# A Pool memset of a small scratch tensor after each indirect scatter of expert output rows

A Trainium2 kernel in raw Bass, reviewed for correctness before it was run.

## The reference

~~~python
import numpy as np
import jax
import jax.numpy as jnp
def _softmax(x, axis=-1):
    return jax.nn.softmax(x, axis=axis)
def _gelu(x):
    return jax.nn.gelu(x, approximate=True)
def _silu(x):
    return jax.nn.silu(x)
def _sigmoid(x):
    return jax.nn.sigmoid(x)
def _layernorm(x, axis=-1, eps=1e-05):
    m = jnp.mean(x, axis=axis, keepdims=True)
    v = jnp.var(x, axis=axis, keepdims=True)
    return (x - m) / jnp.sqrt(v + eps)
def _scatter_add(tgt, idx, src, axis=0):
    return tgt.at[idx].add(src)
def _segment_sum(src, seg, n):
    return jax.ops.segment_sum(src, seg, n)
kernel_name = 'mk_xattn_ffn_d1_seqx_r8_e67ccd'
def setup_inputs(seed: int=0):
    np.random.seed(seed)
    _w = jnp.asarray
    def _rec_inputs():
        import jax
        import jax.numpy as jnp
        _rk = jax.random.key(seed)
        x = 6.313e-05 + 0.9998 * jax.random.normal(jax.random.fold_in(_rk, 1), (4, 512, 128), jnp.float32)
        _lenS = 512 - jax.random.randint(jax.random.fold_in(_rk, 7), (4,), 0, max(1, 512 // 4) + 1, jnp.int32)
        _lenS2 = 77 - jax.random.randint(jax.random.fold_in(_rk, 8), (4,), 0, max(1, 77 // 4) + 1, jnp.int32)
        _ctx_1024P = jax.random.normal(jax.random.fold_in(_rk, 11), (4, 16, 128), jnp.float32)
        _ctx_1024c = jax.random.dirichlet(jax.random.fold_in(_rk, 511), 0.3 * jnp.ones((16,), jnp.float32), (4, 77))
        _ctx_1024t = jnp.einsum('bsk,bkd->bsd', _ctx_1024c, _ctx_1024P)
        _ctx_1024t = _ctx_1024t * jax.lax.rsqrt(jnp.mean(jnp.square(_ctx_1024t)) + 1e-12) * 0.953939
        ctx_1024 = -0.000214406 + 1.00034 * (_ctx_1024t + 0.3 * jax.random.normal(jax.random.fold_in(_rk, 611), (4, 77, 128), jnp.float32))
        return (x, ctx_1024)
    x, ctx_1024 = _rec_inputs()
    def _L0_xattn_setup():
        import jax, jax.numpy as jnp
        import numpy as np
        from jax import lax
        BIG = jnp.float32(1e+30)
        def _pairwise_euclidean(a, b):
            aa = jnp.sum(a * a, axis=-1)[:, None]
            bb = jnp.sum(b * b, axis=-1)[None, :]
            ab = a @ b.T
            return jnp.sqrt(jnp.maximum(aa + bb - 2.0 * ab, 0.0))
        def _dtw_cost(D):
            row0 = jnp.cumsum(D[0])
            def row_step(prev_row, d_row):
                first = d_row[0] + prev_row[0]
                def col_step(left, inp):
                    d_ij, up, diag = inp
                    r = d_ij + jnp.minimum(jnp.minimum(up, left), diag)
                    return (r, r)
                _, rest = lax.scan(col_step, first, (d_row[1:], prev_row[1:], prev_row[:-1]))
                row = jnp.concatenate([first[None], rest])
                return (row, row)
            _, rows = lax.scan(row_step, row0, D[1:])
            return jnp.concatenate([row0[None], rows], axis=0)
        def _backtrack(R, T1, T2):
            L = T1 + T2 - 1
            def step(carry, _):
                i, j, done = carry
                valid = jnp.logical_not(done)
                cd = jnp.where((i > 0) & (j > 0), R[jnp.maximum(i - 1, 0), jnp.maximum(j - 1, 0)], BIG)
                cu = jnp.where(i > 0, R[jnp.maximum(i - 1, 0), j], BIG)
                cl = jnp.where(j > 0, R[i, jnp.maximum(j - 1, 0)], BIG)
                choice = jnp.argmin(jnp.stack([cd, cu, cl]))
                ni = jnp.where(choice <= 1, i - 1, i)
                nj = jnp.where((choice == 0) | (choice == 2), j - 1, j)
                at_origin = (i == 0) & (j == 0)
                ni = jnp.where(at_origin, 0, ni)
                nj = jnp.where(at_origin, 0, nj)
                return ((ni, nj, done | at_origin), (i, j, valid))
            init = (jnp.int32(T1 - 1), jnp.int32(T2 - 1), jnp.bool_(False))
            _, (i_idx, j_idx, valid) = lax.scan(step, init, None, length=L)
            return (i_idx, j_idx, valid)
        def _align_one(small, large):
            T_small, d = small.shape
            T_large = large.shape[0]
            D = _pairwise_euclidean(small, large)
            R = _dtw_cost(D)
            i_idx, j_idx, valid = _backtrack(R, T_small, T_large)
            contrib = small[i_idx] * valid[:, None].astype(small.dtype)
            expanded = jnp.zeros((T_large, d), dtype=small.dtype).at[j_idx].add(contrib)
            return expanded
        key = jax.random.key(seed)
        k1, k2 = jax.random.split(key)
        teacher = jax.random.normal(k1, (16, 50, 128), dtype=jnp.float32)
        student = jax.random.normal(k2, (16, 75, 128), dtype=jnp.float32)
        return {'teacher_features': teacher, 'student_features': student}
    _L0_xattn_all = _L0_xattn_setup()
    _L0_xattn_in = {k: v for k, v in _L0_xattn_all.items() if k in ()}
    del _L0_xattn_all
    def _L0_ffn_setup():
        import jax, jax.numpy as jnp
        import numpy as np
        H = 128
        I = 4 * H
        E = 8
        K = 2
        B, S = (2, 128)
        STD = 0.02 / np.sqrt(H)
        key = jax.random.key(seed)
        ks = jax.random.split(key, 8)
        x = jax.random.normal(ks[0], (B, S, H), dtype=jnp.float32)
        gate_w = jax.random.normal(ks[1], (H, E), dtype=jnp.float32) * STD
        bias = jnp.zeros((E,), dtype=jnp.float32)
        up_w = jax.random.normal(ks[2], (E, H, I), dtype=jnp.float32) * STD
        up_b = jnp.zeros((E, I), dtype=jnp.float32)
        down_w = jax.random.normal(ks[3], (E, I, H), dtype=jnp.float32) * STD
        down_b = jnp.zeros((E, H), dtype=jnp.float32)
        sw_up = jax.random.normal(ks[4], (H, I), dtype=jnp.float32) * STD
        sb_up = jnp.zeros((I,), dtype=jnp.float32)
        sw_down = jax.random.normal(ks[5], (I, H), dtype=jnp.float32) * STD
        sb_down = jnp.zeros((H,), dtype=jnp.float32)
        return {'x': x, 'gate_w': gate_w, 'bias': bias, 'up_w': up_w, 'up_b': up_b, 'down_w': down_w, 'down_b': down_b, 'sw_up': sw_up, 'sb_up': sb_up, 'sw_down': sw_down, 'sb_down': sb_down}
    _L0_ffn_all = _L0_ffn_setup()
    _L0_ffn_in = {k: v for k, v in _L0_ffn_all.items() if k in ('gate_w', 'bias', 'up_w', 'up_b', 'down_w', 'down_b', 'sw_up', 'sb_up', 'sw_down', 'sb_down')}
    del _L0_ffn_all
    return {'x': x, 'ctx_1024': ctx_1024, 'L0_ffn_gate_w': _L0_ffn_in['gate_w'], 'L0_ffn_bias': _L0_ffn_in['bias'], 'L0_ffn_up_w': _L0_ffn_in['up_w'], 'L0_ffn_up_b': _L0_ffn_in['up_b'], 'L0_ffn_down_w': _L0_ffn_in['down_w'], 'L0_ffn_down_b': _L0_ffn_in['down_b'], 'L0_ffn_sw_up': _L0_ffn_in['sw_up'], 'L0_ffn_sb_up': _L0_ffn_in['sb_up'], 'L0_ffn_sw_down': _L0_ffn_in['sw_down'], 'L0_ffn_sb_down': _L0_ffn_in['sb_down']}
def reference(x, ctx_1024, L0_ffn_gate_w, L0_ffn_bias, L0_ffn_up_w, L0_ffn_up_b, L0_ffn_down_w, L0_ffn_down_b, L0_ffn_sw_up, L0_ffn_sb_up, L0_ffn_sw_down, L0_ffn_sb_down):
    import jax
    import jax.numpy as jnp
    def _L0_xattn_ref(teacher_features, student_features):
        import jax, jax.numpy as jnp
        import numpy as np
        from jax import lax
        BIG = jnp.float32(1e+30)
        def _pairwise_euclidean(a, b):
            aa = jnp.sum(a * a, axis=-1)[:, None]
            bb = jnp.sum(b * b, axis=-1)[None, :]
            ab = a @ b.T
            return jnp.sqrt(jnp.maximum(aa + bb - 2.0 * ab, 0.0))
        def _dtw_cost(D):
            row0 = jnp.cumsum(D[0])
            def row_step(prev_row, d_row):
                first = d_row[0] + prev_row[0]
                def col_step(left, inp):
                    d_ij, up, diag = inp
                    r = d_ij + jnp.minimum(jnp.minimum(up, left), diag)
                    return (r, r)
                _, rest = lax.scan(col_step, first, (d_row[1:], prev_row[1:], prev_row[:-1]))
                row = jnp.concatenate([first[None], rest])
                return (row, row)
            _, rows = lax.scan(row_step, row0, D[1:])
            return jnp.concatenate([row0[None], rows], axis=0)
        def _backtrack(R, T1, T2):
            L = T1 + T2 - 1
            def step(carry, _):
                i, j, done = carry
                valid = jnp.logical_not(done)
                cd = jnp.where((i > 0) & (j > 0), R[jnp.maximum(i - 1, 0), jnp.maximum(j - 1, 0)], BIG)
                cu = jnp.where(i > 0, R[jnp.maximum(i - 1, 0), j], BIG)
                cl = jnp.where(j > 0, R[i, jnp.maximum(j - 1, 0)], BIG)
                choice = jnp.argmin(jnp.stack([cd, cu, cl]))
                ni = jnp.where(choice <= 1, i - 1, i)
                nj = jnp.where((choice == 0) | (choice == 2), j - 1, j)
                at_origin = (i == 0) & (j == 0)
                ni = jnp.where(at_origin, 0, ni)
                nj = jnp.where(at_origin, 0, nj)
                return ((ni, nj, done | at_origin), (i, j, valid))
            init = (jnp.int32(T1 - 1), jnp.int32(T2 - 1), jnp.bool_(False))
            _, (i_idx, j_idx, valid) = lax.scan(step, init, None, length=L)
            return (i_idx, j_idx, valid)
        def _align_one(small, large):
            T_small, d = small.shape
            T_large = large.shape[0]
            D = _pairwise_euclidean(small, large)
            R = _dtw_cost(D)
            i_idx, j_idx, valid = _backtrack(R, T_small, T_large)
            contrib = small[i_idx] * valid[:, None].astype(small.dtype)
            expanded = jnp.zeros((T_large, d), dtype=small.dtype).at[j_idx].add(contrib)
            return expanded
        return jax.vmap(_align_one)(teacher_features, student_features)
    def _L0_ffn_ref(x, gate_w, bias, up_w, up_b, down_w, down_b, sw_up, sb_up, sw_down, sb_down):
        import jax, jax.numpy as jnp
        import numpy as np
        H = 128
        I = 4 * H
        E = 8
        K = 2
        B, S = (2, 128)
        STD = 0.02 / np.sqrt(H)
        b, s, h = x.shape
        xf = x.reshape(-1, h)
        T = xf.shape[0]
        scores = jax.nn.sigmoid(xf @ gate_w + bias)
        top_scores, top_idx = jax.lax.top_k(scores, K)
        top_scores = top_scores / (jnp.sum(top_scores, axis=-1, keepdims=True) + 1e-06)
        w = jnp.zeros((T, E), dtype=xf.dtype).at[jnp.arange(T)[:, None], top_idx].add(top_scores)
        up = jnp.einsum('th,ehi->tei', xf, up_w) + up_b
        hact = jax.nn.gelu(up, approximate=False)
        eo = jnp.einsum('tei,eih->teh', hact, down_w) + down_b
        combined = jnp.einsum('teh,te->th', eo * 0.1, w)
        shared = (jax.nn.gelu(xf @ sw_up + sb_up, approximate=False) @ sw_down + sb_down) * 0.1
        out = (shared + combined).reshape(b, s, h)
        out = out / (jnp.max(jnp.abs(out), axis=-1, keepdims=True) + 1e-06)
        return out
    x = x + _L0_xattn_ref(ctx_1024, _layernorm(x, axis=-1))
    x = x + _L0_ffn_ref(_layernorm(x, axis=-1), L0_ffn_gate_w, L0_ffn_bias, L0_ffn_up_w, L0_ffn_up_b, L0_ffn_down_w, L0_ffn_down_b, L0_ffn_sw_up, L0_ffn_sb_up, L0_ffn_sw_down, L0_ffn_sb_down)
    return x
_drawn_inputs = setup_inputs
def setup_inputs(seed=0):
    import zlib
    import numpy as np
    out = dict(_drawn_inputs(seed))
    spreads = {'L0_ffn_bias': (0.0, 0.1),
     'L0_ffn_up_b': (0.0, 0.8),
     'L0_ffn_down_b': (0.0, 0.1),
     'L0_ffn_sb_up': (0.0, 0.8),
     'L0_ffn_sb_down': (0.0, 0.1)}
    factors = {'L0_ffn_up_w': 8.0, 'L0_ffn_down_w': 8.0, 'L0_ffn_sw_up': 8.0, 'L0_ffn_sw_down': 8.0}
    for name, (base, spread) in spreads.items():
        noise = np.random.default_rng([zlib.crc32(name.encode()), seed]).standard_normal(out[name].shape)
        drawn = base * np.exp(spread * noise) if base else spread * noise
        out[name] = jnp.asarray(drawn.astype(out[name].dtype))
    for name, factor in factors.items():
        out[name] = (out[name] * factor).astype(out[name].dtype)
    return out
~~~

## The kernel before

This version passed the check below.

Parts that the change does not touch are left out, as marked.

~~~python
from contextlib import ExitStack
import concourse.bass as bass
from concourse import mybir
F32 = mybir.dt.float32
F16 = mybir.dt.float16
BF16 = mybir.dt.bfloat16
U32 = mybir.dt.uint32
ALU = mybir.AluOpType
ACT = mybir.ActivationFunctionType
AX_X = mybir.AxisListType.X
P = 128
B, S, H = 4, 512, 128
SMALL = 77
TILES = B * S // P
TPB = S // P
BLOCKS = 16
W = S // BLOCKS
STEPS = SMALL + BLOCKS - 1
LANES = B * BLOCKS
DIST_BOUNDS = 0, 4, 16, 40, STEPS
PAIRS = 2 * (W + 1)
SHIP_BOUNDS = 0, 40, 62, 86, STEPS
PER = 3
QS = -(-(SMALL + 1) // PER)
ABOVE = PER * QS - SMALL
GROUP = 32
READ_BOUNDS = 0, *((s - BLOCKS + ABOVE + 1) // PER for s in SHIP_BOUNDS[2:-1]), QS
LOW = 4 * S
LAG = 14
TERMS = 3
PAD = BLOCKS - 1
PITCH = B * S
DRAM_ROWS = SMALL + 2 * PAD + (B - 1) * BLOCKS
CHOICE_PITCH = 2 * PITCH
D_PIECES = 11
BIG = 1e30
EPS = 1e-5
E, TOP = 8, 2
I = 4 * H
NCH = I // P
SLOTS = 2
Y_SLOTS = 4
HALVES = 2
ET = 2 * P
PARTS = ET // P
TILES_EACH = B * S // ET
CAPACITY = B * S + ET
PAD_ROW = E * CAPACITY
POOL_PATH = B - 1
ROW_HOMES = 10
ROUTED = (0, TPB), (TPB, TILES)
EXPERT_TILES = (TOP * B * S + E * (ET - 1)) // ET
EARLY_BATCHES = B - 1
FULL_FIRST = -(-(TOP * EARLY_BATCHES * S - E * (ET - 1)) // ET)
WHOLE_TILES = (TOP * B * S + E * (P - 1)) // P // PARTS
HALF_TILES = EXPERT_TILES - WHOLE_TILES
HALF_AT = 10, 14, 18, 22
WSCALE = 256.0
OUT_SCALE = 0.1
def build(nc, x, ctx_in, gate_w, gate_b, up_w, up_b, down_w, down_b, sw_up, sb_up, sw_down, sb_down, out):
    with ExitStack() as stack:
        def sb(name, shape, dt=F32):
            return stack.enter_context(nc.sbuf_tensor(name, shape, dt))
        def sem(name):
            return stack.enter_context(nc.semaphore(name))
        banks = [stack.enter_context(nc.psum_tensor(f"bank{i}", [P, 512], F32)) for i in range(8)]
# ... lines 67 to 107 left out
        on_path = dist[:, 0:2, :].rearrange("p b s -> p (b s)").bitcast(BF16).rearrange("p (b s) -> p b s", s=S)
        held = dist[:, 2:4, :].rearrange("p b s -> p (b s)").bitcast(F16).rearrange("p (b s) -> p b s", s=S)
        x2 = sb("x2", [P, TILES, H])
        padding = sb("padding", [P, PARTS, H + 2])
        def piece(n):
            return arena_d[:, n * I:(n + 1) * I] if n < D_PIECES else arena_g[:, (n - D_PIECES) * I:(n - D_PIECES + 1) * I]
        exits = arena_b[:, 0:PER * S].bitcast(F16).rearrange("p (k s) -> p k s", k=PER)
        def halves(arena, first, n=1):
            return arena[:, first * S // 2:(first + n) * S // 2].bitcast(F16)
        targets = [halves(arena_b, 2 * PER + k) for k in range(PER)]
        stays = [halves(arena_c, k) for k in range(PER)]
        lowered = [halves(arena_c, PER + k) for k in range(PER)]
        below = halves(arena_c, 2 * PER)
        reach = [halves(arena_a, k) for k in range(PER * (PER - 1) // 2)]
        met_at = sb("met_at", [P, QS, PER], F16)
        met_own = sb("met_own", [P, PER, QS])
        met_sum = sb("met_sum", [P, PER])
        met_batch = sb("met_batch", [P, PER, B], F16)
        bounds = sb("bounds", [SMALL, 2, B])
        columns = sb("columns", [P, S], F16)
        own_q = sb("own_q", [P, B, QS], F16)
        own_row = sb("own_row", [P, B, SMALL + 6], F16)
        of_batch = sb("of_batch", [P, B], F16)
        ctx_terms = sb("ctx_terms", [SMALL, TERMS, B, H], BF16)
        minus_small = sb("minus_small", [SMALL, SMALL], BF16)
        up_hi = sb("up_hi", [P, (E + 1) * I], F16)
        up_lo = sb("up_lo", [P, (E + 1) * I], F16)
        down_hi = sb("down_hi", [P, (E + 1) * I], F16)
        down_lo = sb("down_lo", [P, (E + 1) * I], F16)
        gate_ld = sb("gate_ld", [P, E])
        gate_hi = sb("gate_hi", [P, E], F16)
        gate_lo = sb("gate_lo", [P, E], F16)
        gate_b_sb = sb("gate_b_sb", [P, E])
        bias_ld = sb("bias_ld", [(E + 1) * NCH, P])
        up_bias = sb("up_bias", [P, E + 1, NCH])
        tile_bias = sb("tile_bias", [P, EXPERT_TILES, NCH])
        shared_b = sb("shared_b", [P, 1])
        gatesT = sb("gatesT", [P, TILES * E])
        same_token = sb("same_token", [P, TILES, E])
        logits = sb("logits", [P, TILES, E])
        score = sb("score", [P, TILES, E])
        score2 = sb("score2", [P, TILES, E])
        top = sb("top", [P, TOP, TILES])
        is_top = sb("is_top", [P, TILES, E])
        met = sb("met", [P, TILES, E])
        pick = sb("pick", [P, TOP, TILES, E])
        picked = sb("picked", [P, TILES, E], F16)
        denom = sb("denom", [P, TILES])
        part = sb("part", [P, TOP, TILES, E])
        gates = sb("gates", [P, TILES, E])
        not_earlier = sb("not_earlier", [P, P], F16)
        ones16 = sb("ones16", [P, P], F16)
        carry_on = [sb(f"carry_on{i}", [P, E, t1 - t0]) for i, (t0, t1) in enumerate(ROUTED)]
        first_row = sb("first_row", [P, len(ROUTED) + 1, E])
        thresholds = sb("thresholds", [P, E, TILES_EACH])
        tile_no = sb("tile_no", [P, EXPERT_TILES])
        running = [sb(f"running{i}", [P, E, t1 - t0]) for i, (t0, t1) in enumerate(ROUTED)]
        offset = [sb(f"offset{i}", [P, E, t1 - t0]) for i, (t0, t1) in enumerate(ROUTED)]
        exceeds = sb("exceeds", [P, E, TILES_EACH])
        full = sb("full", [P, E, TILES_EACH])
        full_upto = sb("full_upto", [P, E, TILES_EACH])
        rest_upto = sb("rest_upto", [P, E, TILES_EACH])
        ones_each = sb("ones_each", [P, E * TILES_EACH])
        turn_of = sb("turn_of", [P, E, TILES_EACH])
        past_half = sb("past_half", [P, E, TILES_EACH])
        half_only = sb("half_only", [P, E, TILES_EACH])
        half_upto = sb("half_upto", [P, E, TILES_EACH])
        half_turn = sb("half_turn", [P, E, TILES_EACH])
        row_from_pad = sb("row_from_pad", [P, E, TILES_EACH])
        column_of = sb("column_of", [P, E, TILES_EACH])
        own_turn = sb("own_turn", [P, 1])
        early_full = sb("early_full", [P, E])
        found = sb("found", [P, E * TILES_EACH])
        found2 = sb("found2", [P, E * TILES_EACH])
        place = sb("place", [P, TILES, E])
        slot = sb("slot", [P, TOP, TILES], U32)
        end_row = sb("end_row", [1, E], U32)
        tile_row_f = sb("tile_row_f", [EXPERT_TILES, 1])
        tile_row = sb("tile_row", [EXPERT_TILES, 1], U32)
        tile_column = sb("tile_column", [EXPERT_TILES, 1], U32)
        of_expert = sb("of_expert", [P, EXPERT_TILES, E])
        biased = sb("biased", [P, EXPERT_TILES, E])
        yT_hi = arena_a[:, 0:TILES * P // 2].bitcast(F16)
        yT_lo = arena_a[:, TILES * P // 2:TILES * P].bitcast(F16)
        by_token = arena_b[:, 0:TILES * H], arena_c[:, 0:TILES * H]
        accT = arena_d[:, 0:B * S]
        bias_of_tile = arena_a[:, 0:TILES * H]
        at_turn = arena_c[:, TILES * (H + 2):TILES * (H + 2) + EXPERT_TILES * TILES_EACH]
        def within(arena, start, shape, dt=F32):
            n = 1
            for m in shape:
                n *= m
            n = n // 2 if dt == F16 else n
            view = arena[:, start:start + n]
            view = view.bitcast(F16) if dt == F16 else view
            names = " ".join("abc"[:len(shape)])
            sizes = dict(zip("abc", shape))
            return view.rearrange(f"p ({names}) -> p {names}", **sizes), start + n
        x_flat = x_sb[:].rearrange("p n d -> p (n d)")
        result, at = within(x_flat, 0, (B, TPB, H))
        hid, at = within(arena_f, 0, (SLOTS, HALVES, I * PARTS // HALVES))
        hid_hi, at = within(arena_d, TILES * H, (SLOTS, HALVES, I * PARTS // HALVES), F16)
        shared_hi = [within(arena_b, b * NCH * S // 2, (NCH, S), F16)[0] for b in range(B - 1)]
        shared_hi.append(within(arena_f, STEPS * PAIRS - NCH * S // 2, (NCH, S), F16)[0])
        y_row, at = within(arena_d, at, (Y_SLOTS, PARTS, H))
        S_LAST = at
        xT, at = within(arena_a, TILES * P, (SLOTS, HALVES * ET), F16)
        x_row, at = within(arena_f, B * S, (ROW_HOMES, PARTS * (H + 2)))
        x_row = x_row.rearrange("p k (n d) -> p k n d", n=PARTS)
        hid_lo, at = within(arena_g, 0, (SLOTS, HALVES, I * PARTS // HALVES), F16)
        shared_g, at = within(arena_g, at, (2, S))
        shared_lo = []
        for b in range(B - 1):
            half, at = within(arena_g, at, (NCH, S), F16)
            shared_lo.append(half)
        shared_lo.append(within(arena_d, S_LAST, (NCH, S), F16)[0])
        row_and_place2, at = within(arena_c, 0, (TILES, H + 2))
        weight = row_and_place[:, :, H + 1], row_and_place2[:, :, H + 1]
        peak = sb("peak", [P, B, TPB])
        peak_eps = sb("peak_eps", [P, B, TPB])
        inv_peak = sb("inv_peak", [P, B, TPB])
        dist_dram = nc.dram_tensor("dist_dram", (DRAM_ROWS, PITCH), F32, kind="Internal")
        choice_dram = nc.dram_tensor("choice_dram", (DRAM_ROWS, CHOICE_PITCH), F16, kind="Internal")
        sorted_dram = nc.dram_tensor("sorted_dram", (PAD_ROW + ET, H + 2), F32, kind="Internal")
        expert_dram = nc.dram_tensor("expert_dram", (TOP * B * S, H), F32, kind="Internal")
        x_in = [sem(f"x_in{b}") for b in range(B)]
        ctx_ld = sem("ctx_ld")
        small_ld = sem("small_ld")
        stage_ld = [sem(f"stage_ld{e}") for e in range(E + 1)]
        const_ready = sem("const_ready")
        pads_ready = sem("pads_ready")
        big_ready = sem("big_ready")
        ffn_const_ready = sem("ffn_const_ready")
        pool_step = sem("pool_step")
        stats_ready = sem("stats_ready")
        var_ready = sem("var_ready")
        sd_ready = sem("sd_ready")
        rstd_ready = sem("rstd_ready")
        y_ready = sem("y_ready")
        yT_in_psum = sem("yT_in_psum")
        yT_ready = sem("yT_ready")
        ctxT_in_psum = sem("ctxT_in_psum")
        ctxT_ready = sem("ctxT_ready")
        aa_ready = sem("aa_ready")
        d2_in_psum = sem("d2_in_psum")
        d2_ready = sem("d2_ready")
        dist_ready = sem("dist_ready")
        pad_out = sem("pad_out")
        dist_out = sem("dist_out")
        dsk_in = [sem(f"dsk_in{k}") for k in range(len(DIST_BOUNDS) - 1)]
        lanes_ready = sem("lanes_ready")
        inputs_ready = sem("inputs_ready")
        cost_ready = sem("cost_ready")
        rows_cleared = sem("rows_cleared")
        above_out = sem("above_out")
        walk_const_ready = sem("walk_const_ready")
        terms_ready = sem("terms_ready")
        term_in_psum = sem("term_in_psum")
        x_in_psum = sem("x_in_psum")
        stays_ready = sem("stays_ready")
        lowered_ready = sem("lowered_ready")
        table_step = sem("table_step")
        whole_exits_ready = sem("whole_exits_ready")
        part_exits_ready = sem("part_exits_ready")
        walked_by_act = sem("walked_by_act")
        walked_by_pool = sem("walked_by_pool")
        walked_by_pe = sem("walked_by_pe")
        met_step = sem("met_step")
        met_ready = sem("met_ready")
        bounds_in_psum = sem("bounds_in_psum")
        bounds_ready = sem("bounds_ready")
        held_ready = sem("held_ready")
        on_path_ready = sem("on_path_ready")
        compared = sem("compared")
        choice_out = [sem(f"choice_out{k}") for k in range(len(SHIP_BOUNDS) - 1)]
        rows_in = sem("rows_in")
        added_in_psum = sem("added_in_psum")
        x2_ready = sem("x2_ready")
        scaled_ready = sem("scaled_ready")
        split_const_ready = sem("split_const_ready")
        rest_in_psum = sem("rest_in_psum")
        halves_hi = sem("halves_hi")
        halves_lo = sem("halves_lo")
        small_hi = sem("small_hi")
        biasT_in_psum = sem("biasT_in_psum")
        up_bias_ready = sem("up_bias_ready")
        tile_bias_ready = sem("tile_bias_ready")
        weights_ready = sem("weights_ready")
        stats2_ready = sem("stats2_ready")
        var2_ready = sem("var2_ready")
        sd2_ready = sem("sd2_ready")
        rstd2_ready = sem("rstd2_ready")
        shift_ready = sem("shift_ready")
        y2_ready = sem("y2_ready")
        y2T_in_psum = sem("y2T_in_psum")
        y2T_hi_ready = sem("y2T_hi_ready")
        y2T_lo_ready = sem("y2T_lo_ready")
        logits_in_psum = sem("logits_in_psum")
        logits_ready = sem("logits_ready")
        score_ready = sem("score_ready")
        route = sem("route")
        aside_ready = sem("aside_ready")
        picked_ready = sem("picked_ready")
        ranks_in_psum = sem("ranks_in_psum")
        gates_ready = sem("gates_ready")
        gatesT_in_psum = sem("gatesT_in_psum")
        gatesT_ready = sem("gatesT_ready")
        bias_cleared = sem("bias_cleared")
        bias_in = sem("bias_in")
        slots_ready = sem("slots_ready")
        ends_ready = sem("ends_ready")
        table_ready = sem("table_ready")
        pads_out = sem("pads_out")
        early_scattered = sem("early_scattered")
        late_scattered = sem("late_scattered")
        row_hi_ready = sem("row_hi_ready")
        row_lo_by_pool = sem("row_lo_by_pool")
        second_places = sem("second_places")
        second_in = [sem(f"second_in{b}") for b in range(B)]
        pool_held = sem("pool_held")
        path_by_pool = sem("path_by_pool")
        x_row_in = [sem(f"x_row_in{k}") for k in range(ROW_HOMES)]
        xT_in_psum = sem("xT_in_psum")
        xT_by_dve = sem("xT_by_dve")
        xT_by_act = sem("xT_by_act")
        up_done = sem("up_done")
        gelu_done = sem("gelu_done")
        hid_hi_ready = sem("hid_hi_ready")
        hid_ready = sem("hid_ready")
        y_done = sem("y_done")
        y_row_ready = sem("y_row_ready")
        y_row_out = [sem(f"y_row_out{k}") for k in range(Y_SLOTS)]
        s_up_done = sem("s_up_done")
        s_gelu_done = sem("s_gelu_done")
        s_hi_ready = sem("s_hi_ready")
        s_hi_by_dve = sem("s_hi_by_dve")
        s_hid_ready = sem("s_hid_ready")
        s_down_done = sem("s_down_done")
        accT_ready = sem("accT_ready")
        total_in_psum = sem("total_in_psum")
        by_token_in = [sem(f"by_token_in{b}") for b in range(B)]
# ... lines 349 to 355 left out
        UP_BANK = 0
        XT_BANKS = 4, 7
        S_DOWN_BANKS = 2, 3
        S_UP_BANKS = 0, 1, 6, 7
        GATES_BANK = 4
        RANK_BANKS = 4, 5
        Y_BANKS = 5, 6
        SPLIT_BANKS = 5, 6
        WALK_BANK = 4
        WARM = 18
        SPARE_BANK = 4
        TERM_BANKS = 7, 4
        BOUNDS_BANK = 7
# ... lines 369 to 538 left out
            pool.wait_ge(pool_step, 3)
            pool.affine_select(out=own_q[:], in_=own_q[:], compare_op=ALU.not_equal, fill=1.0, base=0,
                               pattern=[[-GROUP, B], [-1, QS]], channel_multiplier=1)
            pool.affine_select(out=own_row[:], in_=own_row[:], compare_op=ALU.not_equal, fill=1.0, base=2,
                               pattern=[[-PER * GROUP, B], [-1, SMALL + 6]], channel_multiplier=PER)
            pool.affine_select(out=of_batch[:], in_=of_batch[:], compare_op=ALU.is_ge, fill=0.0, base=0,
                               pattern=[[-GROUP, B]], channel_multiplier=1).then_inc(pool_step, 1)
            pool.wait_ge(pool_step, 4)
            pool.affine_select(out=of_batch[:], in_=of_batch[:], compare_op=ALU.is_ge, fill=0.0, base=GROUP - 1,
                               pattern=[[GROUP, B]], channel_multiplier=-1)
            pool.tensor_tensor(own_q[:, 0:2], own_q[:, 0:2], own_q[:, 2:4], ALU.add)
            pool.tensor_tensor(own_row[:, 0:2], own_row[:, 0:2], own_row[:, 2:4], ALU.add).then_inc(pool_step, 1)
            pool.wait_ge(pool_step, 5)
            pool.tensor_tensor(own_q[:, 0], own_q[:, 0], own_q[:, 1], ALU.add)
            pool.tensor_tensor(own_row[:, 0], own_row[:, 0], own_row[:, 1], ALU.add).then_inc(walk_const_ready, 1)
            pool.memset(same_token[:], 1.0)
            pool.memset(padding[:], 0.0)
            pool.memset(not_earlier[:], 0.0)
            pool.memset(scale_up[:], 0.0)
            pool.memset(minus_one[:], 0.0)
            pool.memset(ones16[:], 1.0)
            for kept in carry_on:
                pool.memset(kept[:], 1.0)
            pool.iota(thresholds[:], pattern=[[CAPACITY, E], [ET, TILES_EACH]], base=0, channel_multiplier=0,
                      allow_small_or_imprecise_dtypes=True)
            pool.iota(first_row[:, 0], pattern=[[CAPACITY, E]], base=0, channel_multiplier=0,
                      allow_small_or_imprecise_dtypes=True)
            pool.iota(by_batch(row_and_place[:, :, H].bitcast(U32)), pattern=[[S, B], [1, TPB]], base=0, channel_multiplier=TPB)
            pool.memset(ident16[:], 0.0)
            pool.iota(tile_no[:], pattern=[[1, EXPERT_TILES]], base=1, channel_multiplier=0,
                      allow_small_or_imprecise_dtypes=True)
            pool.iota(row_from_pad[:], pattern=[[CAPACITY, E], [ET, TILES_EACH]], base=-PAD_ROW, channel_multiplier=0,
                      allow_small_or_imprecise_dtypes=True)
            pool.iota(column_of[:], pattern=[[I, E], [0, TILES_EACH]], base=0, channel_multiplier=0,
                      allow_small_or_imprecise_dtypes=True)
            pool.iota(own_turn[:], pattern=[[0, 1]], base=1, channel_multiplier=1,
                      allow_small_or_imprecise_dtypes=True)
            pool.memset(ones_each[:], 1.0).then_inc(pool_step, 1)
            pool.wait_ge(pool_step, 6)
            for kept in carry_on:
                pool.memset(kept[:, :, 0], 0.0)
            pool.memset(same_token[:, :, 0], 0.0)
            pool.iota(padding[:, :, H].bitcast(U32), pattern=[[0, PARTS]], base=TOP * B * S, channel_multiplier=0)
            pool.affine_select(out=ident16[:], in_=ident16[:], compare_op=ALU.not_equal, fill=1.0, base=0,
                               pattern=[[-1, P]], channel_multiplier=1)
            pool.affine_select(out=not_earlier[:], in_=not_earlier[:], compare_op=ALU.is_ge, fill=-1.0, base=-1,
                               pattern=[[1, P]], channel_multiplier=-1).then_inc(ffn_const_ready, 1)
            pool.affine_select(out=scale_up[:], in_=scale_up[:], compare_op=ALU.not_equal, fill=WSCALE, base=0,
                               pattern=[[-1, P]], channel_multiplier=1)
            pool.affine_select(out=minus_one[:], in_=minus_one[:], compare_op=ALU.not_equal, fill=-1.0, base=0,
                               pattern=[[-1, P]], channel_multiplier=1).then_inc(split_const_ready, 1)
            pool.wait_ge(small_hi, 1)
            pool.tensor_tensor(gate_lo[:], gate_ld[:], gate_hi[:], ALU.subtract).then_inc(weights_ready, 1)
            pool.wait_ge(weights_ready, 1)
            pool.wait_ge(d2_in_psum, B)
            pool.memset(row_plane, 0.0).then_inc(rows_cleared, 1)
            def meet(q, column):
                group = slice(GROUP, 2 * GROUP)
                return pool.tensor_copy(met_at[group, q, :].unsqueeze(2), exits[group, :, column])
            pool.wait_ge(rows_cleared, 1)
            pool.wait_ge(whole_exits_ready, 1)
            walk(pool, 1, meet).then_inc(walked_by_pool, 1)
            pool.wait_ge(bounds_ready, 1)
            pool.tensor_scalar(held[:, POOL_PATH], columns[0:SMALL], bounds[:, 0, POOL_PATH:POOL_PATH + 1],
                               bounds[:, 1, POOL_PATH:POOL_PATH + 1], ALU.max, ALU.min).then_inc(pool_held, 1)
            pool.wait_ge(pool_held, 1)
            pool.tensor_tensor(held[:, POOL_PATH], held[:, POOL_PATH], columns[0:SMALL], ALU.subtract).then_inc(pool_held, 1)
            pool.wait_ge(pool_held, 2)
            pool.tensor_scalar(on_path[:, POOL_PATH], held[:, POOL_PATH], 0.0, None, ALU.is_equal).then_inc(path_by_pool, 1)
            pool.iota(by_batch(row_and_place2[:, :, H].bitcast(U32)), pattern=[[S, B], [1, TPB]], base=B * S, channel_multiplier=TPB
                      ).then_inc(second_places, 1)
            pool.wait_ge(row_hi_ready, 1)
            pool.tensor_tensor(row_lo[:, batch_tiles(0)], y2[:, batch_tiles(0), :], row_hi[:, batch_tiles(0)], ALU.subtract
                               ).then_inc(row_lo_by_pool, 1)
            pool.wait_ge(second_places, 1)
            pool.wait_ge(row_lo_by_pool, 1)
            def scatter(k, t0, t1, done):
                for t in range(t0, t1):
                    if k and t % TPB == 0:
                        pool.wait_ge(second_in[t // TPB], 16)
                    elif t >= TPB and t % PARTS == 0:
                        pool.wait_ge(row_lo_by_pool, (t - TPB) // PARTS + 2)
                    src = row_and_place2 if k else row_and_place
                    pool.indirect_dma_start(
                        out=sorted_dram.ap(), in_=src[:, t, :], in_offset=None,
                        out_offset=bass.IndirectOffsetOnAxis(ap=slot[:, k, t:t + 1], axis=0)
                    ).then_inc(done, 16)
            def low_rows(t0):
                t = slice(t0, t0 + PARTS)
                pool.wait_ge(row_hi_ready, t0 // TPB + 1)
                pool.tensor_tensor(row_lo[:, t], y2[:, t, :], row_hi[:, t], ALU.subtract).then_inc(row_lo_by_pool, 1)
            pool.wait_ge(slots_ready, 1)
            scatter(0, 0, TPB, early_scattered)
            pool.wait_ge(slots_ready, 2)
            scatter(1, 0, PARTS, early_scattered)
            low_rows(TPB)
            scatter(1, PARTS, TPB, early_scattered)
            low_rows(TPB + PARTS)
            pool.wait_ge(slots_ready, TOP + 1)
            scatter(0, TPB, 2 * TPB, early_scattered)
            low_rows(2 * TPB)
            scatter(0, 2 * TPB, 2 * TPB + PARTS, early_scattered)
            low_rows(2 * TPB + PARTS)
            scatter(0, 2 * TPB + PARTS, 3 * TPB, early_scattered)
            pool.wait_ge(slots_ready, TOP + 2)
            scatter(1, TPB, TPB + PARTS, early_scattered)
            low_rows(3 * TPB)
            scatter(1, TPB + PARTS, 3 * TPB, early_scattered)
            low_rows(3 * TPB + PARTS)
            for k in range(TOP):
                scatter(k, EARLY_BATCHES * TPB, TILES, late_scattered)
            for j in range(EXPERT_TILES):
                pool.wait_ge(y_row_ready, j + 1)
                for n in range(parts(j)):
                    place_of = x_row[:, j % ROW_HOMES, n, H:H + 1].bitcast(U32)
                    pool.indirect_dma_start(
                        out=expert_dram.ap(), in_=y_row[:, j % Y_SLOTS, n, :], in_offset=None,
                        out_offset=bass.IndirectOffsetOnAxis(ap=place_of, axis=0),
                        bounds_check=TOP * B * S - 1, oob_is_err=False
                    ).then_inc(y_row_out[j % Y_SLOTS], 16)
        @block.scalar
        def _(act):
            act.dma_start(ctx_sb[:], ctx_in.rearrange("b i d -> i b d")).then_inc(ctx_ld, 16)
            act.wait_ge(ctx_ld, 16)
            for b in range(B):
                act.activation(ctxsq[:], ctx_sb[:, b, :], ACT.Square, accum_out=aa[:, b:b + 1]).then_inc(aa_ready, 1)
                act.wait_ge(aa_ready, b + 1)
            act.wait_ge(ctxT_in_psum, 1)
            act.mul(ctxm2T[:].rearrange("p b i -> p (b i)"), banks[7][:, 0:B * SMALL], -2.0).then_inc(ctxT_ready, 1)
            act.wait_ge(const_ready, 1)
            for b in range(B + 1):
                if b < B:
                    t = batch_tiles(b)
                    act.wait_ge(var_ready, b + 1)
                    act.activation(sd[:, t], mv[:, t, 1], ACT.Sqrt, bias=eps[:]).then_inc(sd_ready, 1)
                if b:
                    act.wait_ge(yT_in_psum, b)
                    act.activation(yT[:, b - 1, :], banks[b - 1][:], ACT.Copy).then_inc(yT_ready, 1)
                    act.activation(ysqT[:, b - 1, :], banks[b - 1][:], ACT.Square).then_inc(yT_ready, 1)
            for b in range(B):
                act.wait_ge(d2_ready, b + 1)
                act.activation(dist[:, b, :], dist[:, b, :], ACT.Sqrt).then_inc(dist_ready, 1)
            act.wait_ge(small_ld, 16 * 5)
            act.mul(shared_b[:], shared_b[:], WSCALE)
            act.mul(gate_ld[:], gate_ld[:], WSCALE).then_inc(scaled_ready, 1)
            act.wait_ge(biasT_in_psum, 1)
            act.activation(up_bias[:].rearrange("p e c -> p (e c)"), banks[0][:, 0:(E + 1) * NCH], ACT.Copy
                           ).then_inc(up_bias_ready, 1)
            act.wait_ge(scaled_ready, 1)
            act.activation(gate_hi[:], gate_ld[:], ACT.Copy).then_inc(small_hi, 1)
            for n in range(2 * (E + 1) + 1):
                if n < 2 * (E + 1):
                    hi = up_hi if n % 2 == 0 else down_hi
                    act.wait_ge(stage_ld[n // 2], 32)
                    act.activation(hi[:, n // 2 * I:(n // 2 + 1) * I], piece(n), ACT.Copy, scale=WSCALE
                                   ).then_inc(halves_hi, 1)
                if n:
                    lo = up_lo if n % 2 == 1 else down_lo
                    act.wait_ge(rest_in_psum, n)
                    act.activation(lo[:, (n - 1) // 2 * I:((n - 1) // 2 + 1) * I], banks[SPLIT_BANKS[(n - 1) % 2]][:],
                                   ACT.Copy).then_inc(halves_lo, 1)
            act.activation(minus_small[:], minus_one[0:SMALL, 0:SMALL], ACT.Copy)
            act.activation(ctx_terms[:, 0], ctx_sb[:], ACT.Copy).then_inc(terms_ready, 1)
            for k in range(1, TERMS):
                act.wait_ge(term_in_psum, k)
                act.activation(ctx_terms[:, k].rearrange("p b d -> p (b d)"), banks[TERM_BANKS[k - 1]][0:SMALL, :], ACT.Copy
                               ).then_inc(terms_ready, 1)
            for k in (2, 3):
                act.wait_ge(choice_out[k], 16)
                read_rows(act, k, range(B // 2, B))
            def keep(to, row, a, scale, done):
                act.activation(to.rearrange("p (k c) -> p k c", c=W), row_choice[:, row, :, a, :], ACT.Copy, scale=scale
                               ).then_inc(done, 1)
            act.wait_ge(rows_in, 16 * B * (len(READ_BOUNDS) - 1))
            keep(stays[0], 0, 0, 1.0, stays_ready)
            for row in range(1, PER):
                keep(lowered[row], row, 1, -LOW / 2, lowered_ready)
                keep(stays[row], row, 0, 1.0, stays_ready)
            def meet(q, column):
                group = slice(0, GROUP)
                return act.activation(met_at[group, q, :].unsqueeze(2), exits[group, :, column], ACT.Copy)
            act.wait_ge(whole_exits_ready, 1)
            walk(act, 0, meet).then_inc(walked_by_act, 1)
            def keep_sum(b):
                act.activation(x2[:, batch_tiles(b), :], banks[b][:].rearrange("p (n d) -> p n d", d=H), ACT.Copy
                               ).then_inc(x2_ready, 1)
            def deviation(g):
                t = batch_tiles(g)
                act.wait_ge(var2_ready, g + 1)
                act.activation(sd[:, t], mv[:, t, 1], ACT.Sqrt, bias=eps[:]).then_inc(sd2_ready, 1)
            def normalise(g):
                act.wait_ge(shift_ready, g + 1)
                for t in group_list(g):
                    act.activation(y2[:, t, :], summed(t), ACT.Identity, bias=shift[:, t:t + 1],
                                   scale=rstd[:, t:t + 1]).then_inc(y2_ready, 1)
            def turned_high(g):
                act.wait_ge(y2T_in_psum, g + 1)
                act.activation(tiles_of_yT(yT_hi, g), banks[4 + g][:].rearrange("p (b t) -> p b t", t=P),
                               ACT.Copy).then_inc(y2T_hi_ready, 1)
            def high_rows(g):
                act.wait_ge(y2_ready, TPB * (g + 1))
                act.activation(row_hi[:, batch_tiles(g)], y2[:, batch_tiles(g), :], ACT.Copy).then_inc(row_hi_ready, 1)
            def squash(i):
                t = slice(*ROUTED[i])
                act.wait_ge(logits_ready, i + 1)
                act.activation(score[:, t], logits[:, t], ACT.Sigmoid).then_inc(score_ready, 1)
            deviation(0)
            normalise(0)
            deviation(1)
            turned_high(0)
            high_rows(0)
            deviation(2)
            squash(0)
            normalise(1)
            deviation(3)
            turned_high(1)
            normalise(2)
            normalise(3)
            turned_high(2)
            turned_high(3)
            high_rows(1)
            squash(1)
            high_rows(2)
            high_rows(3)
            for b in range(B):
                keep_sum(b)
            def shared():
                def keep_down(b):
                    act.wait_ge(s_down_done, b + 1)
                    act.activation(accT[:, b * S:(b + 1) * S], banks[S_DOWN_BANKS[b % 2]][:], ACT.Identity,
                                   bias=shared_b[:]).then_inc(accT_ready, 1)
                for n in range(B * NCH):
                    act.wait_ge(s_up_done, n + 1)
                    b, c = n // NCH, n % NCH
                    if n >= 2:
                        act.wait_ge(s_hid_ready, n - 1)
                    act.activation(shared_g[:, n % 2, :], banks[S_UP_BANKS[n % len(S_UP_BANKS)]][:], ACT.Gelu,
                                   bias=up_bias[:, E, n % NCH:n % NCH + 1], scale=1.0 / WSCALE).then_inc(s_gelu_done, 1)
                    if not cast_by_dve(n):
                        act.wait_ge(s_gelu_done, n + 1)
                        act.activation(shared_hi[b][:, c, :], shared_g[:, n % 2, :], ACT.Copy).then_inc(s_hi_ready, 1)
# ... lines 780 to 1401 left out
_INS = ["x", "ctx_1024"] + ["L0_ffn_" + n for n in ("gate_w", "bias", "up_w", "up_b", "down_w", "down_b",
                                                   "sw_up", "sb_up", "sw_down", "sb_down")]
def kernel(**inputs):
# ... lines 1405 to 1409 left out
    for name in _INS:
        a = np.ascontiguousarray(inputs[name])
        arrays[f"in_{name}"] = a
        args.append(nc.dram_tensor(f"in_{name}", a.shape, mybir.dt.from_np(a.dtype), kind="ExternalInput").ap())
    args.append(nc.dram_tensor("out_0", (B, S, H), F32, kind="ExternalOutput").ap())
# ... lines 1415 to 1418 left out
~~~

## The change

The change allocates a small SBUF tensor, `between`, of 64 fp32 columns on all 128 partitions. In the last Pool loop, a short memset of that tensor follows every `indirect_dma_start` that scatters expert output rows to `expert_dram`. This puts a little Pool engine work between consecutive software-generated DMAs. The scratch feeds nothing, so the data path and all semaphore counts stay as they were.

~~~diff
--- before.py
+++ after.py
@@ -224,8 +224,9 @@
         row_and_place2, at = within(arena_c, 0, (TILES, H + 2))
         weight = row_and_place[:, :, H + 1], row_and_place2[:, :, H + 1]
         peak = sb("peak", [P, B, TPB])
         peak_eps = sb("peak_eps", [P, B, TPB])
+        between = sb("between", [P, 64])
         inv_peak = sb("inv_peak", [P, B, TPB])
         dist_dram = nc.dram_tensor("dist_dram", (DRAM_ROWS, PITCH), F32, kind="Internal")
         choice_dram = nc.dram_tensor("choice_dram", (DRAM_ROWS, CHOICE_PITCH), F16, kind="Internal")
         sorted_dram = nc.dram_tensor("sorted_dram", (PAD_ROW + ET, H + 2), F32, kind="Internal")
@@ -655,8 +656,9 @@
                         out=expert_dram.ap(), in_=y_row[:, j % Y_SLOTS, n, :], in_offset=None,
                         out_offset=bass.IndirectOffsetOnAxis(ap=place_of, axis=0),
                         bounds_check=TOP * B * S - 1, oob_is_err=False
                     ).then_inc(y_row_out[j % Y_SLOTS], 16)
+                    pool.memset(between[:], 0.0)
         @block.scalar
         def _(act):
             act.dma_start(ctx_sb[:], ctx_in.rearrange("b i d -> i b d")).then_inc(ctx_ld, 16)
             act.wait_ge(ctx_ld, 16)
~~~

## The check

The check is the build for the chip, then a run in the instruction-level simulator with its race detector on. The run must end, and the outputs must be finite and agree with the reference within bounds. The ways it can end:

A. it passes
B. a data race: two accesses to the same memory (SBUF, PSUM or DRAM) that nothing orders, a PSUM bank conflict among them
C. a semaphore race: a wait that different increments can meet, or an increment or clear that is not ordered with a wait and can change what the wait sees
D. deadlock or hang: instructions wait on each other for ever, whether the build finds the cycle, the simulator stops, or the run times out
E. NaN or inf turns up in an output or on the way
F. wrong values: finite, but they differ from the reference by more than the check allows
G. a read of memory that was never written or still holds another tile's data, or an access out of bounds
H. the build refuses the kernel: no space, an operand or instruction that the hardware rules do not allow, or a check of the builder such as low-precision accumulation
I. the chip stops the program with an error

## The review, before the run

**What the change touches.** There is one new tensor, `between = sb("between", [P, 64])`, and one new instruction, `pool.memset(between[:], 0.0)`, inside `for n in range(parts(j))`. No semaphore is added and no wait is moved.

**How often it runs.** `EXPERT_TILES` is (4096 + 8·255)//256 = 23. `WHOLE_TILES` is 5112//128//2 = 19, which leaves 4 half tiles. If `parts(j)` gives 2 for a whole tile and 1 for a half tile, the memset runs 42 times over the same 256 bytes of every partition.

**Ordering of `between`.** The only writer is Pool and there are no readers. No cross-engine hazard is therefore possible, and the only hazard is write after write on Pool itself.
- From (j=0, n=0) to (j=0, n=1), the first memset carries no `.then_inc`. The next Pool instruction is the indirect DMA, then the second memset. No wait stands between them.
- From j to j+1 there is `pool.wait_ge(y_row_ready, j + 1)`. That semaphore reports that `y_row` was filled. Its producer may depend on `y_row_out`, but a DMA increments that, not a memset. No wait can observe that a memset completed.
- The DMA in between is issued in program order, and issue does not prove that an earlier engine instruction completed. The Trainium skill's GPSIMD page says consecutive Pool instructions are not a barrier, and that completion gates only what waits on the instruction's semaphore.

**Would the detector care on one engine?** On silicon, each Q7 core rewrites its own partitions with the same zeros, so the data is harmless. The existing code shows the discipline it keeps.
- ScalarE's junk output `ctxsq[:]` is rewritten per batch, and each trip has `.then_inc(aa_ready, 1)` and `act.wait_ge(aa_ready, b + 1)`. The `aa` columns are disjoint, so inside the loop that wait serves only the overwrite of the scratch.
- On Pool, `pool.memset(kept[:], 1.0)` and `pool.memset(kept[:, :, 0], 0.0)` are separated by `pool.wait_ge(pool_step, 6)`, and `same_token` is treated the same way.
- - The `held` steps on Pool are separated by waits on `pool_held`.

No visible same-engine overwrite lacks an ordering increment. The new memset is the first exception.

**Checked and safe.**
- Semaphore counts: `y_row_out[j % Y_SLOTS]` still gains 16 per DMA, and `y_row_ready` is unchanged. An unsignalled memset cannot alter any wait.
- Deadlock: memset waits on nothing, so no cycle can form.
- `y_row` and `x_row` reuse: `between` is a fresh allocation, not a view of an arena, so it cannot alias DMA sources or the offsets in `place_of`.
- Values: nothing reads `between`, and zero is finite.
- Legality: the target is fp32 in SBUF with 128 partitions and no PSUM operand, which Pool may write.
- Uninitialised reads: none are added.

**Space.** `between` costs 256 bytes per partition. The kernel reuses arenas heavily. The visible tensors add up to a large share of the roughly 208 KiB that is usable, and some allocations are hidden. An overflow is possible but would need the old slack to be under 256 bytes.

**Least trusted place.** The least trusted line is `pool.memset(between[:], 0.0)` itself. Trips (0,0) and (0,1) write the same bytes, and no increment or wait separates them. The fix is either a semaphore that each memset increments and the next one waits for, or a distinct slice per trip.

Chances: A 22%, B 67%, C 1%, D 1%, E 0.5%, F 0.5%, G 1%, H 6%, I 1%.

Forecast: B

## The result

The version failed with a data race.

~~~text
RaceCondition: Single-core race (core 0)
WRITE(between) without proper synchronization with prior op WRITE(between) which is Pool instruction #125, but this WRITE is only synchronized with Pool instructions through #115.
Prior Instruction I-1254 :  PL Memset out=[dt.float32@between_set:[[64, 128], [1, 64]]] mode=Const constant=0 
Current Instruction I-1258 :  PL Memset out=[dt.float32@between_set:[[64, 128], [1, 64]]] mode=Const constant=0 
~~~

## The repair

A later version passed the same check. Against the failing version:

~~~diff
--- before.py
+++ after.py
@@ -219,19 +219,18 @@
         shared_lo = []
         for b in range(B - 1):
             half, at = within(arena_g, at, (NCH, S), F16)
             shared_lo.append(half)
         shared_lo.append(within(arena_d, S_LAST, (NCH, S), F16)[0])
         row_and_place2, at = within(arena_c, 0, (TILES, H + 2))
         weight = row_and_place[:, :, H + 1], row_and_place2[:, :, H + 1]
         peak = sb("peak", [P, B, TPB])
         peak_eps = sb("peak_eps", [P, B, TPB])
-        between = sb("between", [P, 64])
         inv_peak = sb("inv_peak", [P, B, TPB])
         dist_dram = nc.dram_tensor("dist_dram", (DRAM_ROWS, PITCH), F32, kind="Internal")
         choice_dram = nc.dram_tensor("choice_dram", (DRAM_ROWS, CHOICE_PITCH), F16, kind="Internal")
         sorted_dram = nc.dram_tensor("sorted_dram", (PAD_ROW + ET, H + 2), F32, kind="Internal")
         expert_dram = nc.dram_tensor("expert_dram", (TOP * B * S, H), F32, kind="Internal")
         x_in = [sem(f"x_in{b}") for b in range(B)]
         ctx_ld = sem("ctx_ld")
         small_ld = sem("small_ld")
         stage_ld = [sem(f"stage_ld{e}") for e in range(E + 1)]
@@ -644,26 +643,27 @@
             pool.wait_ge(slots_ready, TOP + 2)
             scatter(1, TPB, TPB + PARTS, early_scattered)
             low_rows(3 * TPB)
             scatter(1, TPB + PARTS, 3 * TPB, early_scattered)
             low_rows(3 * TPB + PARTS)
             for k in range(TOP):
                 scatter(k, EARLY_BATCHES * TPB, TILES, late_scattered)
             for j in range(EXPERT_TILES):
                 pool.wait_ge(y_row_ready, j + 1)
+                if j >= SLOTS:
+                    pool.wait_ge(y_row_out[(j - SLOTS) % Y_SLOTS], scattered((j - SLOTS) % Y_SLOTS, j - SLOTS + 1))
                 for n in range(parts(j)):
                     place_of = x_row[:, j % ROW_HOMES, n, H:H + 1].bitcast(U32)
                     pool.indirect_dma_start(
                         out=expert_dram.ap(), in_=y_row[:, j % Y_SLOTS, n, :], in_offset=None,
                         out_offset=bass.IndirectOffsetOnAxis(ap=place_of, axis=0),
                         bounds_check=TOP * B * S - 1, oob_is_err=False
                     ).then_inc(y_row_out[j % Y_SLOTS], 16)
-                    pool.memset(between[:], 0.0)
         @block.scalar
         def _(act):
             act.dma_start(ctx_sb[:], ctx_in.rearrange("b i d -> i b d")).then_inc(ctx_ld, 16)
             act.wait_ge(ctx_ld, 16)
             for b in range(B):
                 act.activation(ctxsq[:], ctx_sb[:, b, :], ACT.Square, accum_out=aa[:, b:b + 1]).then_inc(aa_ready, 1)
                 act.wait_ge(aa_ready, b + 1)
             act.wait_ge(ctxT_in_psum, 1)
             act.mul(ctxm2T[:].rearrange("p b i -> p (b i)"), banks[7][:, 0:B * SMALL], -2.0).then_inc(ctxT_ready, 1)
~~~

## Which parts matter

Each of these was run through the same check:

- only the part of the repair at lines 653 to 653 (from `for n in range(parts(j)):`) of the failing version: failed with a data race, as before
- only the part of the repair at lines 660 to 660 (from `pool.memset(between[:], 0.0)`) of the failing version: passed the check

## Why

**The fault.** The fault is `pool.memset(between[:], 0.0)` inside `for n in range(parts(j)):`. Every pass writes the whole of the same tensor, `between = sb("between", [P, 64])`. The memset has no `.then_inc`, and nothing waits for it before the next one.

**Order of events.**
1. Pool passes `pool.wait_ge(y_row_ready, j + 1)`.
2. It issues an `indirect_dma_start`, whose `.then_inc(y_row_out[j % Y_SLOTS], 16)` signals the DMA's completion.
3. It issues a memset of `between`.
4. For the next `n` it issues another indirect DMA and then a memset of the same bytes. No wait stands between the two memsets.

The only signal raised inside the loop comes from a DMA. That DMA was issued ahead of the memset that follows it in the same pass, so its completion says nothing about that memset. The next DMA is issued after the memset, but it does not wait for it either.

**The tool's message.** It names two writes of `between`, both Pool memsets over `[[64, 128], [1, 64]]`. The earlier one is Pool instruction #125. At the later one, the detector could show completion of Pool instructions only through #115. Program order on Pool did not close that gap, so the second write counts as unordered with the first.

**Which repair lines matter.** The run of parts decides this.
- Deleting only the memset line passed the check. In that run `between` was still allocated, so the allocation was harmless and its removal in the full repair is tidying.
- Making only the change before `for n in range(parts(j)):` failed with a data race, as before. That change adds `if j >= SLOTS:` and `pool.wait_ge(y_row_out[(j - SLOTS) % Y_SLOTS], ...)`. The wait is skipped for j = 0 and 1. It stands outside the `n` loop, so it never comes between the two memsets of one tile. It also counts DMA completions and not memsets.

Deletion is a cure and does not merely quiet the detector. The overwrite no longer exists, and nothing read `between`, so no result depended on it. The added wait limits how far the scatters run ahead of their completion. It has no part in removing this race.

**Other repairs, not run.** A semaphore could be incremented by each memset and waited for before the next. Each pass could instead write its own column of `between`.

**What is not settled.** `parts` and `scattered` are in lines left out, and the message gives no trip number. If the detector numbers engine instructions and DMAs and not waits, #125 fits the memset of the first pass. The last `low_rows` subtraction, whose increment brings `row_lo_by_pool` to the 7 that `scatter` later waits for, would be #115, the eight late scatters #116 to #123, and the first expert scatter #124. The message does not confirm this numbering. The text of the partial run's failure is not shown beyond its being a data race as before. Whether the added wait would order memsets of different tiles in the detector's eyes is also open.

## On a chip

Harm to the outputs is not to be expected. By the Trainium skill's "GPSIMD Engine Reference", each Q7 core works on its own 16 partitions and starts the next instruction when its share of the last is finished, and the code writes the same zeros each time and never reads `between`. No chip run is shown.

## The review in hindsight

The forecast was right. The deciding step was following the memset's completion and not its issue: "`y_row_out`, but a DMA increments that, not a memset. No wait can observe that a memset completed." The partial run does not test this: the `y_row_out` wait it adds is skipped for j = 0 and 1 and does not stand between the two memsets of one tile, so a race there would remain whatever that wait reports.

The second deciding step was asking whether one engine may overwrite a scratch tensor without a wait. The review answered it from code that already passed: the `ctxsq` loop with `act.wait_ge(aa_ready, b + 1)`, and the Pool memsets of `carry_on` separated by `pool.wait_ge(pool_step, 6)`. That pattern hinted at what the detector requires, though code that waits and passes does not prove that the wait is needed.

The pair it singled out, (0,0) and (0,1), rests on `parts(0)` being 2. The function is not visible, and the review marked the count as conditional. The tool's message does not name the trips; its #115 and #125 fit (0,0) as the earlier write under the numbering described in the section Why. The two fixes it offered were not run, and it did not mention the simplest one, deletion, which did pass alone.

## What to carry to other kernels

When a VectorE, ScalarE or Pool instruction that writes a fixed scratch tensor is put into a loop, look for the wait or explicit drain that orders each write with the next, even if that one engine does all the writing and nothing reads the result. The race detector here did not accept program order on Pool. A DMA's completion semaphore does not report an engine instruction issued beside it. Removing the overwrite passed; the run with an added DMA wait still raced, but that wait did not stand between the memsets of one tile.
